# A change to a kernel

A Trainium2 kernel in Tile for eight cores. Each change is traced through the code before it is run; then its result is given, and at the end why.

## The inputs

From the reference program:

~~~python
kernel_name = 'mk_adj_resnorm_d2_adj_r2_95c6bc'
_drawn_inputs = setup_float32
def setup_float32(seed: int=0):
    np.random.seed(seed)
    _w = jnp.asarray
    def _rec_inputs():
        import jax
        import jax.numpy as jnp
        _gk = jax.random.key(0)
        x = -0.0002928 + 1 * jax.random.normal(jax.random.fold_in(_gk, 1), (2048, 512), jnp.float32)
        _a = jax.random.bernoulli(jax.random.fold_in(_gk, 2), 0.00390625, (2048, 2048))
        _a = jnp.logical_or(_a, jnp.swapaxes(_a, -1, -2))
        _a = jnp.logical_or(_a, jnp.eye(2048, dtype=bool))
        _af = _a.astype(jnp.float32)
        adj = _af
        return (x, adj)
    x, adj = _rec_inputs()
    def _L0_gnn_setup():
        import jax, jax.numpy as jnp
        import numpy as np
        N = 2048
        D_IN = 512
        H = 16
        DH = D_IN // H
        ALPHA = 0.2
        MASK_VAL = -65500.0
        key = jax.random.key(0)
        ks = jax.random.split(key, 7)
        x = jax.random.normal(ks[0], (N, D_IN), dtype=jnp.float32)
        adj = jax.random.randint(ks[1], (N, N), 0, 2).astype(jnp.float32)
        s = 1.0 / np.sqrt(D_IN)
        W_seq = jax.random.normal(ks[2], (D_IN, D_IN), dtype=jnp.float32) * s
        a1 = jax.random.normal(ks[3], (DH,), dtype=jnp.float32) / np.sqrt(DH)
        a2 = jax.random.normal(ks[4], (DH,), dtype=jnp.float32) / np.sqrt(DH)
        W_out = jax.random.normal(ks[5], (D_IN, D_IN), dtype=jnp.float32) * s
        b_out = jax.random.normal(ks[6], (D_IN,), dtype=jnp.float32) * 0.01
        return {'x': x, 'adj': adj, 'W_seq': W_seq, 'a1': a1, 'a2': a2, 'W_out': W_out, 'b_out': b_out}
    _L0_gnn_all = _L0_gnn_setup()
    _L0_gnn_in = {k: v for k, v in _L0_gnn_all.items() if k in ('W_seq', 'a1', 'a2', 'W_out', 'b_out')}
    del _L0_gnn_all
    def _L1_gnn_setup():
        import jax, jax.numpy as jnp
        import numpy as np
        N = 4096
        D = 512
        def adjacent_mat(adj):
            adj = adj + jnp.eye(adj.shape[0], dtype=adj.dtype)
            deg = jnp.sum(adj, axis=1)
            dinv = jnp.where(deg > 0, deg ** (-0.5), 0.0).astype(adj.dtype)
            return dinv[:, None] * adj * dinv[None, :]
        key = jax.random.key(0)
        k1, k2 = jax.random.split(key)
        x = jax.random.normal(k1, (N, D), dtype=jnp.float32)
        Coefficient2 = 1e-08 * jnp.ones((N, N), dtype=jnp.float32)
        A = jax.random.uniform(k2, (N, N), dtype=jnp.float32)
        return {'x': x, 'Coefficient2': Coefficient2, 'A': A}
    _L1_gnn_all = _L1_gnn_setup()
    _L1_gnn_in = {k: v for k, v in _L1_gnn_all.items() if k in ()}
    del _L1_gnn_all
    return {'x': x, 'adj': adj, 'L0_gnn_W_seq': _L0_gnn_in['W_seq'], 'L0_gnn_a1': _L0_gnn_in['a1'], 'L0_gnn_a2': _L0_gnn_in['a2'], 'L0_gnn_W_out': _L0_gnn_in['W_out'], 'L0_gnn_b_out': _L0_gnn_in['b_out']}
def setup_float32(seed=0):
    import zlib
    import numpy as np
    out = dict(_drawn_inputs(seed))
    spreads = {}
    factors = {}
    for name, (base, spread) in spreads.items():
        noise = np.random.default_rng([zlib.crc32(name.encode()), seed]).standard_normal(out[name].shape)
        drawn = base * np.exp(spread * noise) if base else spread * noise
        out[name] = jnp.asarray(drawn.astype(out[name].dtype))
    for name, factor in factors.items():
        out[name] = (out[name] * factor).astype(out[name].dtype)
    return out
def setup_inputs():
    return {k: jnp.asarray(v).astype(jnp.bfloat16) for k, v in setup_float32(0).items()}
~~~

## The kernel

This version passes the check below.

~~~python
from concourse import mybir
import concourse.bass as bass
from concourse.masks import make_identity
A = mybir.AluOpType
AF = mybir.ActivationFunctionType
BF = mybir.dt.bfloat16
F32 = mybir.dt.float32
AX = mybir.AxisListType
N, D, H, DH = 2048, 512, 16, 32
NI = 256
CLAMP = 40.0
LIMIT = 40.0
VW = H * (DH + 1)
VS = VW + 2
VR = VS + 2 * H
PATTERN = ("CBAA", "CBDB")
BIG = 2.0 ** 100
def input_shard_spec():
    return {"x": (("core_a", "core_b", "hbm"), None)}
def kernel(tc, ins, outs):
    nc = tc.nc
    x, adj, W, a1, a2, Wo, bo = (ins[k] for k in (
        "x", "adj", "L0_gnn_W_seq", "L0_gnn_a1", "L0_gnn_a2", "L0_gnn_W_out", "L0_gnn_b_out"))
    out = outs[0]
    with (
        tc.sbuf_pool(name="const", bufs=1) as cp,
        tc.sbuf_pool(name="big", bufs=1) as bp,
        tc.sbuf_pool(name="work", bufs=2) as wp,
        tc.sbuf_pool(name="relu", bufs=3) as rp,
        tc.sbuf_pool(name="R", bufs=6) as Rp,
        tc.sbuf_pool(name="exact", bufs=1) as xp,
        tc.psum_pool(name="pu", bufs=6) as pu,
        tc.psum_pool(name="pacc", bufs=1) as pacc,
    ):
        pm = pu
        Wt = bp.tile([128, 4, 512], BF, name="Wt")
        ab = cp.tile([128, 2, DH], BF, name="ab")
        nc.scalar.dma_start(out=ab[:, 0, :], in_=a1[:].partition_broadcast(128))
        nc.scalar.dma_start(out=ab[:, 1, :], in_=a2[:].partition_broadcast(128))
        nc.sync.dma_start(out=Wt[:], in_=W[:, :].rearrange("(t p) f -> p t f", p=128))
        xI = bp.tile([128, 2, 512], BF, name="xI")
        nc.sync.dma_start(out=xI[:], in_=x[:, :].rearrange("(t p) f -> p t f", p=128))
        pid = nc.sync.partition_id()
        arow = bp.tile([128, 2, N], BF, name="arow")
        for t in range(2):
            nc.sync.dma_start(out=arow[:, t, :], in_=adj[bass.ds(pid * NI + t * 128, 128), :])
        U16 = mybir.dt.uint16
        GT = bp.tile([128, 8, NI], BF, name="GT")
        V = bp.tile([128, 2, 8, VR], U16, name="V")
        Z = bp.tile([128, 2, 8, 512], BF, name="Z")
        Y = bp.tile([128, 2, 8, 512], BF, name="Y")
        O = bp.tile([128, 2, 8, 512], BF, name="O")
        ET = mybir.EngineType
        ENGS = {ET.PE, ET.DVE, ET.Activation, ET.Pool}
        with tc.collective(replica_groups=[list(range(8))], shared_outs=[GT[:], V[:], Z[:], Y[:], O[:]], sems=9) as cc:
            sm = cc.sems
            adjT = bp.tile([128, 16, NI], BF, name="adjT")
            warms = []
            SumT = bp.tile([128, 16, NI], BF, name="SumT")
            acl = bp.tile([128, 16, NI], BF, name="acl")
            def warm(n, out=None, rhs=None):
                if out is None:
                    warms.append(pm.tile([128, 512], F32, tag="m", name=f"warm{len(warms)}"))
                    out = warms[-1][:]
                if rhs is None:
                    rhs = zeros[:, 0:out.shape[1]]
                for _ in range(n):
                    nc.tensor.matmul(out, lhsT=zeros[:, 0:128], rhs=rhs, start=True, stop=True)
            def adj_block(t, tt, eng):
                pt = pm.tile([128, 8, 128], BF, tag="m", name=f"at{t}{tt}")
                for c in range(8):
                    nc.tensor.transpose(pt[:, c, :], arow[:, t, (2 * c + tt) * 128:(2 * c + tt + 1) * 128], ident[:])
                dst = adjT[:].rearrange("p (c two) i -> p two c i", two=2)[:, tt, :, t * 128:(t + 1) * 128]
                return eng(dst, pt[:])
            def sums(j4):
                d = nc.vector.tensor_tensor(out=SumT[:, 4 * j4:4 * j4 + 4, :], in0=acl[:, 4 * j4:4 * j4 + 4, :], in1=adjT[:, 4 * j4:4 * j4 + 4, :], op=A.add)
                tc.add_manual_dep(d.ins, last_mask.ins.name, mybir.DependencyInfo(mybir.DependencyClass.Sync, mybir.DependencyReason.DATA), reason="after the attention")
            sched = tc.manual_schedule(engines=ENGS)
            sched.__enter__()
            Wa = cp.tile([128, 4, 2, 128], BF, name="Wa")
            zeros = cp.tile([128, 512], BF, name="zeros")
            nc.vector.memset(zeros[:], 0.0)
            warm(7)
            nc.vector.memset(Wa[:], 0.0)
            ident = cp.tile([128, 128], BF, name="ident")
            make_identity(nc, ident[:])
            ones_bf = cp.tile([128, 128], BF, name="ones_bf")
            nc.vector.memset(ones_bf[:], 1.0)
            mhalf = cp.tile([128, 2], F32, name="mhalf")
            nc.vector.memset(mhalf[:], -0.5)
            degs = cp.tile([128, 2, 2], F32, name="degs")
            nc.vector.memset(degs[:], 1.0)
            Wl = cp.tile([128, 4, 2, H], BF, name="Wl")
            ohs = cp.tile([128, DH], F32, name="ohs")
            nc.vector.tensor_reduce(out=ohs[:], in_=ident[:].rearrange("p (r c) -> p c r", r=4), axis=AX.X, op=A.add)
            neg4 = cp.tile([128, 1], F32, name="neg4")
            nc.vector.tensor_scalar(out=neg4[:], in0=ohs[:, 4:5], scalar1=-1.0, scalar2=None, op0=A.mult)
            nc.vector.memset(neg4[32:64, :], 0.0)
            ohq = cp.tile([128, 4], F32, name="ohq")
            nc.vector.tensor_reduce(out=ohq[:], in_=ident[:].rearrange("p (q c) -> p q c", q=4), axis=AX.X, op=A.add)
            acol = cp.tile([128, 2], F32, name="acol")
            apr = cp.tile([128, 2, DH], F32, name="apr")
            nc.vector.tensor_tensor(out=apr[:], in0=ab[:], in1=ohs[:].unsqueeze(1).to_broadcast([128, 2, DH]), op=A.mult)
            nc.vector.tensor_reduce(out=acol[:], in_=apr[:], axis=AX.X, op=A.add)
            blk = cp.tile([128, 2, 4], BF, name="blk")
            for a in range(2):
                nc.vector.tensor_scalar(out=blk[:, a, :], in0=ohq[:], scalar1=acol[:, a:a + 1], scalar2=None, op0=A.mult)
            WT = bp.tile([128, 4, 512], BF, name="WT")
            for f in range(4):
                pt = pm.tile([128, 512], BF, tag="m", name=f"WTp{f}")
                for k in range(4):
                    nc.tensor.transpose(pt[:, k * 128:(k + 1) * 128], Wt[:, k, f * 128:(f + 1) * 128], ident[:])
                (nc.scalar.copy if f % 2 else nc.vector.tensor_copy)(WT[:, f, :], pt[:])
            xT = bp.tile([128, 4, NI], BF, name="xT")
            for kk in range(2):
                pt = pm.tile([128, 2, 256], BF, tag="m", name=f"xTp{kk}")
                for k in range(2):
                    for t in range(2):
                        nc.tensor.transpose(pt[:, k, t * 128:(t + 1) * 128], xI[:, t, (2 * kk + k) * 128:(2 * kk + k + 1) * 128], ident[:])
                (nc.scalar.copy if kk else nc.vector.tensor_copy)(xT[:, 2 * kk:2 * kk + 2, :], pt[:])
            wa = pm.tile([128, 4, 4, 2, 4], F32, tag="m", name="wa")
            for k in range(4):
                for f in range(4):
                    nc.tensor.matmul(wa[:, k, f].rearrange("p a q -> p (a q)"), lhsT=WT[:, f, k * 128:(k + 1) * 128],
                                     rhs=blk[:].rearrange("p a q -> p (a q)"), start=True, stop=True)
            Wh = Wa[:].rearrange("p k a (r c) -> p k a r c", c=32)[:, :, :, :, 0:4]
            nc.vector.tensor_copy(Wh[:, :, 1], wa[:, :, :, 1, :])
            nc.scalar.copy(Wh[:, :, 0], wa[:, :, :, 0, :])
            for a in (1, 0):
                nc.vector.tensor_tensor(out=Wl[:, :, a, :].rearrange("p k (r q) -> p k r q", q=4), in0=wa[:, :, :, a, :], in1=Wh[:, :, a], op=A.subtract)
            Vown = bp.tile([128, 2, VR], U16, name="Vown")
            nc.gpsimd.memset(Vown[:, :, VW:VS].bitcast(BF), 1.0)
            s1 = cp.tile([128, 2, H], F32, name="s1")
            s2c = cp.tile([128, 2, H], F32, name="s2c")
            Fih = cp.tile([128, 2, H], F32, name="Fih")
            GTown = bp.tile([128, NI], BF, name="GTown")
            CT = bp.tile([128, NI], BF, name="CT")
            def padded(a, dst):
                pt = pm.tile([128, NI], F32, tag="m", name=f"pad{a}")
                for k in range(4):
                    nc.tensor.matmul(pt[:], lhsT=Wa[:, k, a, :], rhs=xT[:, k, :], start=(k == 0), stop=(k == 3))
                nc.scalar.activation(dst, pt[:], AF.Exp, scale=0.8)
            def scores(a):
                scp = pm.tile([128, 2, H], F32, tag="m", name=f"scp{a}")
                for t in range(2):
                    o = scp[:, t, :]
                    for k in range(4):
                        lhsT = xT[:, k, t * 128:(t + 1) * 128]
                        nc.tensor.matmul(o.rearrange("p (r q) -> p r q", q=4), lhsT=lhsT,
                                         rhs=Wa[:, k, a, :].rearrange("p (r c) -> p r c", c=32)[:, :, 0:4], start=(k == 0), stop=False)
                        nc.tensor.matmul(o, lhsT=lhsT, rhs=Wl[:, k, a, :], start=False, stop=(k == 3))
                return scp
            def seq(t):
                ps = pm.tile([128, 512], F32, tag="m", name=f"seq{t}")
                for k in range(4):
                    nc.tensor.matmul(ps[:], lhsT=xT[:, k, t * 128:(t + 1) * 128], rhs=Wt[:, k, :], start=(k == 0), stop=(k == 3))
                Vh = Vown[:, t, 0:VW].bitcast(BF).rearrange("p (h d) -> p h d", h=H)
                nc.scalar.copy(Vh[:, :, DH], Fih[:, t, :])
                nc.vector.tensor_tensor(out=Vh[:, :, 0:DH], in0=ps[:].rearrange("p (h d) -> p h d", h=H),
                                        in1=Fih[:, t, :].unsqueeze(2).to_broadcast([128, H, DH]), op=A.mult)
                cc.remote_dma_broadcast_einops(V[:, t], Vown[:, t], remote_sem=sm[1 + t], repeat="R p f -> S p R f")
            off_edge = bp.tile([128, 2, 2, 4, 128], BF, name="off_edge")
            for t in range(2):
                for tt in range(2):
                    nc.gpsimd.tensor_scalar(out=off_edge[:, t, tt], in0=arow[:, t, :].rearrange("p (c two tt i) -> p c two tt i", two=2, tt=2, i=128)[:, :, 1, tt, :],
                                            scalar1=BIG, scalar2=-BIG, op0=A.mult, op1=A.add)
            padded(1, GTown[:])
            cc.remote_dma_broadcast_einops(GT[:], GTown[:], remote_sem=sm[0], repeat="R p f -> S p R f")
            s2p = scores(1)
            nc.vector.tensor_scalar(out=s2c[:], in0=s2p[:], scalar1=CLAMP, scalar2=-CLAMP, op0=A.min, op1=A.max)
            nc.scalar.activation(Fih[:], s2c[:], AF.Exp, scale=0.2)
            nc.vector.tensor_copy(Vown[:, :, VS:].bitcast(F32), s2p[:])
            padded(0, CT[:])
            seq(0)
            rhsA = bp.tile([128, 4, NI], BF, name="rhsA")
            for q in range(4):
                nc.vector.tensor_scalar(out=rhsA[:, q, :], in0=CT[:], scalar1=ohs[:, q:q + 1], scalar2=neg4[:], op0=A.mult, op1=A.add)
            adj_block(0, 0, nc.scalar.copy)
            seq(1)
            adj_block(0, 1, nc.vector.tensor_copy)
            s1p = scores(0)
            nc.scalar.copy(s1[:], s1p[:])
            cc.wait_inc(sm[0], 16, acquire=[GT[:]])
            for t in range(2):
                cc.wait_inc(sm[1 + t], 16, acquire=[V[:, t]])
            Wot = bp.tile([128, 4, 512], BF, name="Wot")
            brow = cp.tile([1, 512], BF, name="brow")
            x1 = bp.tile([128, 2, 512], F32, name="x1")
            zown = bp.tile([128, 2, 512], BF, name="zown")
            dz = bp.tile([128, 2, 512], F32, name="dz")
            yown = bp.tile([128, 2, 512], BF, name="yown")
            oown = bp.tile([128, 2, 512], BF, name="oown")
            def layernorm(dst, src):
                st = wp.tile([128, 6], F32, tag="st")
                nc.vector.bn_stats(out=st[:], in_=src)
                mv = wp.tile([128, 2], F32, tag="mv")
                nc.vector.bn_aggr(out=mv[:], in_=st[:])
                rs = wp.tile([128, 1], F32, tag="rs")
                nc.vector.tensor_scalar(out=rs[:], in0=mv[:, 1:2], scalar1=1e-5, scalar2=None, op0=A.add)
                nc.gpsimd.tensor_tensor(out=rs[:], in0=rs[:], in1=mhalf[:, 0:1], op=A.pow)
                nc.vector.tensor_scalar(out=dst, in0=src, scalar1=mv[:, 0:1], scalar2=rs[:], op0=A.subtract, op1=A.mult)
            steps = [(t, j) for t in range(2) for j in range(16)]
            accs, Rs, rls, banks = {}, {}, {}, {}
            hns = {}
            def vh(tt, c, h):
                return V[:, tt, c, 0:VW].bitcast(BF)[:, h * 33:h * 33 + 33]
            def rank(s):
                t, j = steps[s]
                tt, c = divmod(j, 8)
                kinds = PATTERN[s % len(PATTERN)]
                banks[s] = [pu.tile([128, 512], F32, tag="m", name=f"u{s}_{r}") for r in range(4)]
                for r in range(4):
                    nc.tensor.matmul(banks[s][r][:].rearrange("p (q i) -> p q i", q=4),
                                     lhsT=GT[32 * r:32 * r + 32, c, tt * 128:(tt + 1) * 128],
                                     rhs=rhsA[32 * r:32 * r + 32, :, t * 128:(t + 1) * 128], start=True, stop=(kinds[r] != "D"))
                for r in range(4):
                    if kinds[r] == "D":
                        nc.tensor.matmul(banks[s][r][:].rearrange("p (q i) -> p q i", q=4), lhsT=off_edge[:, t, tt, c // 2, :],
                                         rhs=ident[:].unsqueeze(1).to_broadcast([128, 4, 128]), start=False, stop=True)
            def mask_of(s):
                t, j = steps[s]
                tt, c = divmod(j, 8)
                return adjT[:, 2 * c + tt, t * 128:(t + 1) * 128]
            def mask4(s, n=4):
                return mask_of(s).unsqueeze(1).to_broadcast([128, n, 128])
            def slot(s, r):
                tiles = Rs[s]
                return tiles[r][:] if r < 2 else tiles[2][:, 4 * (r - 2):4 * (r - 2) + 4, :]
            def weights(s):
                kinds = PATTERN[s % len(PATTERN)]
                Rs[s] = [Rp.tile([128, 4, 128], BF, tag="R0", name=f"R{s}_0"), Rp.tile([128, 4, 128], BF, tag="R1", name=f"R{s}_1"),
                         Rp.tile([128, 8, 128], BF, tag="R2", name=f"R{s}_2")]
                r0 = rp.tile([128, 4, 128], BF, tag="r0", name=f"rl{s}_0")
                r2 = rp.tile([128, 8, 128], BF, tag="r2", name=f"rl{s}_2")
                rls[s] = [r0[:], None, r2[:, 0:4, :], r2[:, 4:8, :], r2]
                for r in range(4):
                    uv = banks[s][r][:].rearrange("p (q i) -> p q i", q=4)
                    if kinds[r] == "B":
                        nc.vector.scalar_tensor_tensor(out=slot(s, r), in0=uv, scalar=1.0 if r == 1 else 0.0, in1=mask4(s), op0=A.max, op1=A.mult)
                    else:
                        nc.scalar.activation(slot(s, r) if kinds[r] == "D" else rls[s][r], uv, AF.Relu)
                        if kinds[r] == "C":
                            nc.gpsimd.tensor_tensor(out=slot(s, r), in0=rls[s][r], in1=mask4(s), op=A.mult)
            def masks(s):
                kinds = PATTERN[s % len(PATTERN)]
                if kinds[2:] == "AA":
                    return nc.vector.tensor_tensor(out=Rs[s][2][:], in0=rls[s][4][:], in1=mask4(s, 8), op=A.mult)
                for r in range(4):
                    if kinds[r] == "A":
                        nc.vector.tensor_tensor(out=slot(s, r), in0=rls[s][r], in1=mask4(s), op=A.mult)
            def new_acc(t):
                if t not in accs:
                    accs[t] = pacc.tile([128, 2, 512], F32, tag="acc", name=f"acc{t}")
                return accs[t]
            def attend(s):
                t, j = steps[s]
                tt, c = divmod(j, 8)
                acc = new_acc(t)
                for k, w in ((0, 132), (1, 265)):
                    nc.tensor.matmul(acc[:, k, 0:w], lhsT=mask_of(s), rhs=V[:, tt, c, k * 264:k * 264 + w].bitcast(BF),
                                     start=(j == 0), stop=False)
                if t == 0 and 4 <= j:
                    for i in range(4 * (j - 4), 4 * (j - 4) + 4):
                        src, half = ((adjT, 1), (acl, 0), (acl, 1))[i // 16]
                        nc.tensor.matmul(acc[:, 0, 264 + half:265 + half], lhsT=src[:, i % 16, half * 128:(half + 1) * 128], rhs=ones_bf[:, 0:1],
                                         start=False, stop=False)
                for h in (4, 5, 6, 7, 8, 9, 10, 11, 12, 13, 14, 15, 0, 1, 2, 3):
                    k, hh = divmod(h, 8)
                    nc.tensor.matmul(acc[:, k, hh * 33:hh * 33 + 33], lhsT=slot(s, h // 4)[:, h % 4, :],
                                     rhs=vh(tt, c, h),
                                     start=False, stop=(j == 15 and h in (15, 3)))
            dinv = cp.tile([128, 2], F32, name="dinv")
            hdinv = cp.tile([128, 2], F32, name="hdinv")
            deg = cp.tile([128, 2], F32, name="deg")
            gpos = cp.tile([128, 2], F32, name="gpos")
            def degrees():
                nc.scalar.activation(deg[:], accs[0][:, 0, 264:266], AF.Copy, bias=1.0, scale=0.5)
                nc.scalar.activation(deg[:, 0:1], accs[0][:, 1, 264:265], AF.Identity, bias=deg[:, 0:1], scale=0.5)
            def degrees2():
                nc.vector.tensor_scalar(out=gpos[:], in0=deg[:], scalar1=0.0, scalar2=None, op0=A.is_gt)
                nc.vector.tensor_scalar(out=deg[:], in0=deg[:], scalar1=1e-30, scalar2=None, op0=A.max)
                nc.gpsimd.tensor_tensor(out=dinv[:], in0=deg[:], in1=mhalf[:], op=A.pow)
            def degrees3():
                nc.vector.tensor_scalar(out=degs[:, :, 0], in0=gpos[:], scalar1=-1e30, scalar2=1e30, op0=A.mult, op1=A.add)
                nc.vector.tensor_tensor(out=degs[:, :, 0], in0=degs[:, :, 0], in1=deg[:], op=A.max)
                nc.vector.tensor_tensor(out=dinv[:], in0=dinv[:], in1=gpos[:], op=A.mult)
                nc.vector.tensor_scalar(out=hdinv[:], in0=dinv[:], scalar1=0.5, scalar2=None, op0=A.mult)
            okc = cp.tile([1, 1], mybir.dt.int32, name="okc")
            big = cp.tile([128, 2], F32, name="big")
            ok = cp.tile([128, 2], BF, name="ok")
            okps = {}
            def guard(k):
                if k == 0:
                    nc.vector.tensor_reduce(out=big[:, 0:1], in_=V[:, :, :, VS:].bitcast(F32), axis=AX.XYZ, op=A.max, apply_absolute_value=True)
                    nc.vector.tensor_reduce(out=big[:, 1:2], in_=s1[:], axis=AX.XY, op=A.max, apply_absolute_value=True)
                elif k == 1:
                    nc.vector.tensor_scalar(out=ok[:], in0=big[:], scalar1=LIMIT, scalar2=None, op0=A.is_le)
                elif k == 2:
                    okps[0] = ps = pm.tile([1, 1], F32, tag="m", name="okps")
                    for i in range(2):
                        nc.tensor.matmul(ps[:], lhsT=ok[:, i:i + 1], rhs=ones_bf[:, 0:1], start=(i == 0), stop=(i == 1))
                    nc.scalar.copy(okc[:], ps[:])
                else:
                    return nc.values_load(okc[0:1, 0:1], min_val=0, max_val=256)
            hids, hTs, es, pss, accs_sb, mvs, rss = {}, {}, {}, {}, {}, {}, {}
            def evac(t):
                accs_sb[t] = a_sb = wp.tile([128, H, DH + 1], F32, tag="accsb", name=f"accsb{t}")
                for b in range(2):
                    nc.scalar.copy(a_sb[:, 8 * b:8 * b + 8, :], accs[t][:, b, 0:264].rearrange("p (h d) -> p h d", h=8))
            def exact(t):
                acc = accs[1]
                id32 = xp.tile([128, 128], F32, name=f"id32{t}", tag="id32")
                nc.vector.tensor_copy(id32[:], ident[:])
                off = xp.tile([128, N], BF, name=f"off{t}", tag="off")
                nc.vector.tensor_scalar(out=off[:], in0=arow[:, t, :], scalar1=-1.0, scalar2=None, op0=A.add)
                for b in range(2):
                    z264 = zeros[:, 0:264]
                    if t == 0:
                        nc.tensor.matmul(acc[:, b, 0:264], lhsT=zeros[:, 0:128], rhs=z264, start=False, stop=True)
                    nc.tensor.matmul(acc[:, b, 0:264], lhsT=zeros[:, 0:128], rhs=z264, start=True, stop=False)
                for h in range(H):
                    u = xp.tile([128, N], F32, name=f"xu{t}{h}", tag="xu")
                    def s2_row(q, n):
                        ps = pm.tile([128, 512], F32, tag="m", name=f"xs{t}{h}{q}{n}")
                        for k in range(4):
                            c, tt = divmod(4 * q + k, 2)
                            nc.tensor.matmul(ps[:, k * 128:(k + 1) * 128],
                                             lhsT=V[:, tt, c, VS + 2 * h:VS + 2 * h + 2].bitcast(F32).to_broadcast([128, 128]), rhs=id32[:],
                                             start=True, stop=True)
                        return ps
                    for q in range(4):
                        nc.vector.tensor_scalar(out=u[:, q * 512:(q + 1) * 512], in0=s2_row(q, 0)[:], scalar1=s1[:, t, h:h + 1], scalar2=None, op0=A.add)
                    nc.vector.scalar_tensor_tensor(out=u[:], in0=u[:], scalar=0.2, in1=u[:], op0=A.mult, op1=A.max)
                    nc.vector.scalar_tensor_tensor(out=u[:], in0=off[:], scalar=65500.0, in1=u[:], op0=A.mult, op1=A.add)
                    mx = wp.tile([128, 1], F32, tag="xm", name=f"xm{t}{h}")
                    nc.vector.tensor_reduce(out=mx[:], in_=u[:], axis=AX.X, op=A.max)
                    nc.vector.tensor_scalar(out=u[:], in0=u[:], scalar1=mx[:], scalar2=None, op0=A.subtract)
                    for q in range(4):
                        f = xp.tile([128, 512], F32, name=f"xf{t}{h}{q}", tag="xf")
                        nc.vector.tensor_scalar(out=f[:], in0=s2_row(q, 1)[:], scalar1=CLAMP, scalar2=-CLAMP, op0=A.min, op1=A.max)
                        uq = u[:, q * 512:(q + 1) * 512]
                        nc.vector.scalar_tensor_tensor(out=uq, in0=f[:], scalar=-0.2, in1=uq, op0=A.mult, op1=A.add)
                    w = [rp.tile([128, 8, 128], BF, tag="r2", name=f"xw{t}{h}{b}") for b in range(2)]
                    for b in range(2):
                        nc.scalar.activation(w[b][:].rearrange("p k i -> p (k i)"), u[:, b * 1024:(b + 1) * 1024], AF.Exp)
                    for q in range(4):
                        pt = pm.tile([128, 4, 128], BF, tag="m", name=f"xt{t}{h}{q}")
                        for k in range(4):
                            nc.tensor.transpose(pt[:, k, :], w[q // 2][:, 4 * (q % 2) + k, :], ident[:])
                        wT = rp.tile([128, 4, 128], BF, tag="r0", name=f"xwT{t}{h}{q}")
                        nc.vector.tensor_copy(wT[:], pt[:])
                        for k in range(4):
                            c, tt = divmod(4 * q + k, 2)
                            nc.tensor.matmul(acc[:, h // 8, (h % 8) * 33:(h % 8) * 33 + 33], lhsT=wT[:, k, :],
                                             rhs=vh(tt, c, h), start=False, stop=(t == 0 and h % 8 == 7 and q == 3 and k == 3))
            def norm(t, psum=False):
                rec = wp.tile([128, H], F32, tag="rec")
                hids[t] = hid = wp.tile([128, H, DH], BF, tag="hid", name=f"hid{t}")
                if not psum:
                    nc.vector.reciprocal(rec[:], accs_sb[t][:, :, DH])
                    nc.vector.tensor_tensor(out=hid[:], in0=accs_sb[t][:, :, 0:DH], in1=rec[:].unsqueeze(2).to_broadcast([128, H, DH]), op=A.mult)
                    return
                for b in range(2):
                    av = accs[1][:, b, 0:264].rearrange("p (h d) -> p h d", h=8)
                    nc.vector.reciprocal(rec[:, 8 * b:8 * b + 8], av[:, :, DH])
                    nc.vector.tensor_tensor(out=hid[:, 8 * b:8 * b + 8, :], in0=av[:, :, 0:DH],
                                            in1=rec[:, 8 * b:8 * b + 8].unsqueeze(2).to_broadcast([128, 8, DH]), op=A.mult)
            def hidT(t):
                hTs[t] = hT = wp.tile([128, 4, 128], BF, tag="hT", name=f"hT{t}")
                hv = hids[t][:].rearrange("p h d -> p (h d)")
                for b in range(2):
                    pt = pm.tile([128, 2, 128], BF, tag="m", name=f"ht{t}{b}")
                    for d in range(2):
                        nc.tensor.transpose(pt[:, d, :], hv[:, (2 * b + d) * 128:(2 * b + d + 1) * 128], ident[:])
                    nc.scalar.copy(hT[:, 2 * b:2 * b + 2, :], pt[:])
            def wout(t, part):
                cols = slice(part * 256, part * 256 + 256)
                ps = pm.tile([128, 256], F32, tag="m", name=f"wo{t}{part}")
                nc.tensor.matmul(ps[:], lhsT=ones_bf[0:1, :], rhs=brow[:, cols], start=True, stop=False)
                for dt in range(4):
                    nc.tensor.matmul(ps[:], lhsT=hTs[t][:, dt, :], rhs=Wot[:, dt, cols], start=False, stop=(dt == 3))
                if part == 0:
                    if t not in es:
                        es[t] = wp.tile([128, 512], F32, tag="e", name=f"e{t}")
                    if t not in accs_sb:
                        accs_sb[t] = wp.tile([128, H, DH + 1], F32, tag="accsb", name=f"accsb{t}")
                    pss[t] = accs_sb[t][:].rearrange("p h d -> p (h d)")[:, 0:512]
                nc.scalar.activation(es[t][:, cols], ps[:], AF.Exp)
                nc.scalar.activation(pss[t][:, cols], ps[:], AF.Relu)
            def resid(t, part):
                e = es[t]
                if part == 0:
                    nc.vector.scalar_tensor_tensor(out=e[:], in0=e[:], scalar=1.0, in1=xI[:, t, :], op0=A.min, op1=A.add)
                elif part == 1:
                    nc.vector.tensor_tensor(out=e[:], in0=pss[t], in1=e[:], op=A.add)
                elif part == 2:
                    st = wp.tile([128, 6], F32, tag="st")
                    nc.vector.bn_stats(out=st[:], in_=e[:])
                    mv = mvs.setdefault(t, None) or wp.tile([128, 2], F32, tag="mv", name=f"mv{t}")
                    mvs[t] = mv
                    nc.vector.bn_aggr(out=mv[:], in_=st[:])
                else:
                    mv = mvs[t]
                    rs = rss.setdefault(t, None) or wp.tile([128, 2], F32, tag="rs2", name=f"rs2_{t}")
                    rss[t] = rs
                    nc.vector.tensor_scalar(out=rs[:], in0=mv[:, 1:2].to_broadcast([128, 2]), scalar1=1e-5, scalar2=None, op0=A.add)
                    nc.vector.tensor_tensor(out=rs[:], in0=rs[:], in1=degs[:, t, :], op=A.mult)
                    nc.gpsimd.tensor_tensor(out=rs[:], in0=rs[:], in1=mhalf[:], op=A.pow)
            def make_z(t):
                e, mv, rs = es[t], mvs[t], rss[t]
                nc.vector.tensor_scalar(out=zown[:, t, :], in0=e[:], scalar1=mv[:, 0:1], scalar2=rs[:, 0:1], op0=A.subtract, op1=A.mult)
            def send_z(t):
                cc.remote_dma_broadcast_einops(Z[:, t], zown[:, t, :], remote_sem=sm[3 + t], repeat="R p f -> S p R f")
            def keep_x1(t):
                e, mv, rs = es[t], mvs[t], rss[t]
                nc.vector.tensor_scalar(out=x1[:, t, :], in0=e[:], scalar1=mv[:, 0:1], scalar2=rs[:, 1:2], op0=A.subtract, op1=A.mult)
                nc.vector.tensor_scalar(out=dz[:, t, :], in0=zown[:, t, :], scalar1=dinv[:, t:t + 1], scalar2=None, op0=A.mult)
            LAG = 5
            for s in range(32):
                rank(s)
                if s >= LAG:
                    attend(s - LAG)
                weights(s)
                if s >= 2:
                    masks(s - 2)
                if s == 2:
                    late = adj_block(1, 0, nc.scalar.copy)
                    for d in (nc.sync.dma_start(out=acl[:], in_=adj[:, bass.ds(pid * NI, NI)].rearrange("(t p) f -> p t f", p=128)),
                              nc.sync.dma_start(out=Wot[:], in_=Wo[:, :].rearrange("(t p) f -> p t f", p=128)),
                              nc.sync.dma_start(out=brow[:], in_=bo[:].unsqueeze(0))):
                        tc.add_manual_dep(d.ins, late.ins.name, mybir.DependencyInfo(mybir.DependencyClass.Sync, mybir.DependencyReason.DATA), reason="late load")
                if s == 3:
                    adj_block(1, 1, nc.scalar.copy)
                if s < 3:
                    warm(4, new_acc(0)[:, 0, 264:512])
                if s == 15 + LAG:
                    degrees()
                if s == 17 + LAG:
                    degrees2()
                if s == 19 + LAG:
                    degrees3()
                if s in (8, 9, 10):
                    guard(s - 8)
                if s == 15 + LAG:
                    evac(0)
                if s == 16 + LAG:
                    norm(0)
                if s == 17 + LAG:
                        hidT(0)
                if s in (18 + LAG, 19 + LAG):
                    wout(0, s - 18 - LAG)
                if 20 + LAG <= s < 24 + LAG:
                    resid(0, s - 20 - LAG)
                if s == 25 + LAG:
                    make_z(0)
                if s == 31:
                    okv = guard(3)
            last_mask = masks(30)
            masks(31)
            sched.__exit__(None, None, None)
            with tc.If(okv < 256, preferred_fallthrough_block=False):
                exact(0)
                norm(0, True)
                hidT(0)
                for part in range(2):
                    wout(0, part)
                for part in range(4):
                    resid(0, part)
                make_z(0)
                exact(1)
                nc.vector.memset(V[:], 0)
                for s in range(32 - LAG, 32):
                    for tile in Rs[s]:
                        nc.gpsimd.memset(tile[:], 0.0)
            with tc.manual_schedule(engines=ENGS):
                send_z(0)
                for s in range(32 - LAG, 32):
                    attend(s)
                keep_x1(0)
                for j4 in range(2):
                    sums(j4)
                norm(1, True)
                for j4 in range(2, 4):
                    sums(j4)
                hidT(1)
                for part in range(2):
                    wout(1, part)
                for part in range(4):
                    resid(1, part)
                make_z(1)
                send_z(1)
                keep_x1(1)
                def propagate(pss, lhs, src, tt):
                    for t in range(2):
                        for r in range(8):
                            nc.tensor.matmul(pss[t][:], lhsT=lhs[:, 2 * r + tt, t * 128:(t + 1) * 128], rhs=src[:, tt, r, :],
                                             start=(tt == 0 and r == 0), stop=(tt == 1 and r == 7))
                ps = [pm.tile([128, 512], F32, tag="m", name=f"y1_{t}") for t in range(2)]
                for tt in range(2):
                    cc.wait_inc(sm[3 + tt], 16, acquire=[Z[:, tt]])
                    propagate(ps, SumT, Z, tt)
                for t in range(2):
                    nc.vector.scalar_tensor_tensor(out=yown[:, t, :], in0=ps[t][:], scalar=hdinv[:, t:t + 1], in1=dz[:, t, :], op0=A.mult, op1=A.add)
                    cc.remote_dma_broadcast_einops(Y[:, t], yown[:, t, :], remote_sem=sm[5 + t], repeat="R p f -> S p R f")
                ps = [pm.tile([128, 512], F32, tag="m", name=f"y2_{t}") for t in range(2)]
                for tt in range(2):
                    cc.wait_inc(sm[5 + tt], 16, acquire=[Y[:, tt]])
                    propagate(ps, adjT, Y, tt)
                for t in range(2):
                    e = wp.tile([128, 512], F32, tag="e", name=f"f{t}")
                    nc.vector.tensor_tensor(out=e[:], in0=ps[t][:], in1=x1[:, t, :], op=A.add)
                    layernorm(oown[:, t, :], e[:])
                    cc.remote_dma_broadcast_einops(O[:, t], oown[:, t, :], remote_sem=sm[7 + t], repeat="R p f -> S p R f")
            for t in range(2):
                cc.wait_inc(sm[7 + t], 16, acquire=[O[:, t]])
        ov = out[:, :].rearrange("(r t p) f -> t p r f", t=2, p=128)
        for t in range(2):
            nc.sync.dma_start(out=ov[t], in_=O[:, t])
~~~

## The check

Each version is built for the chip and then run in the instruction-level simulator with its race detector on. The run must end, and the outputs must be finite and agree with the reference within bounds. A version can fail by a data race, a semaphore race, a deadlock, NaN or inf, wrong values, a read of memory that it has not written, or a refusal by the build. The simulator fills memory that was never written with NaN and refuses most reads of bytes that still belong to an earlier tile. Tile gives a tile its slot at its first write; tiles of one tag take their slots in the order in which the code first writes them, while other ready work may be reordered; a deadlock over slots is found when the kernel is built.

## Change 1, to the kernel above

~~~diff
--- before.py
+++ after.py
@@ -9,6 +9,7 @@
 N, D, H, DH = 2048, 512, 16, 32
 NI = 256
 CLAMP = 40.0
+GMAX = 2.0 ** 46
 LIMIT = 40.0
 VW = H * (DH + 1)
 VS = VW + 2
@@ -52,7 +53,7 @@
         O = bp.tile([128, 2, 8, 512], BF, name="O")
         ET = mybir.EngineType
         ENGS = {ET.PE, ET.DVE, ET.Activation, ET.Pool}
-        with tc.collective(replica_groups=[list(range(8))], shared_outs=[GT[:], V[:], Z[:], Y[:], O[:]], sems=9) as cc:
+        with tc.collective(replica_groups=[list(range(8))], shared_outs=[GT[:], V[:], Z[:], Y[:], O[:]], sems=15) as cc:
             sm = cc.sems
             adjT = bp.tile([128, 16, NI], BF, name="adjT")
             warms = []
@@ -140,6 +141,7 @@
                 for k in range(4):
                     nc.tensor.matmul(pt[:], lhsT=Wa[:, k, a, :], rhs=xT[:, k, :], start=(k == 0), stop=(k == 3))
                 nc.scalar.activation(dst, pt[:], AF.Exp, scale=0.8)
+                nc.vector.tensor_scalar(out=dst, in0=dst, scalar1=GMAX, scalar2=1.0 / GMAX, op0=A.min, op1=A.max)
             def scores(a):
                 scp = pm.tile([128, 2, H], F32, tag="m", name=f"scp{a}")
                 for t in range(2):
@@ -171,6 +173,9 @@
             nc.scalar.activation(Fih[:], s2c[:], AF.Exp, scale=0.2)
             nc.vector.tensor_copy(Vown[:, :, VS:].bitcast(F32), s2p[:])
             padded(0, CT[:])
+            s1p = scores(0)
+            nc.scalar.copy(s1[:], s1p[:])
+            nc.vector.tensor_reduce(out=Vown[:, :, VW + 1].bitcast(BF), in_=s1p[:], axis=AX.X, op=A.max, apply_absolute_value=True)
             seq(0)
             rhsA = bp.tile([128, 4, NI], BF, name="rhsA")
             for q in range(4):
@@ -178,8 +183,6 @@
             adj_block(0, 0, nc.scalar.copy)
             seq(1)
             adj_block(0, 1, nc.vector.tensor_copy)
-            s1p = scores(0)
-            nc.scalar.copy(s1[:], s1p[:])
             cc.wait_inc(sm[0], 16, acquire=[GT[:]])
             for t in range(2):
                 cc.wait_inc(sm[1 + t], 16, acquire=[V[:, t]])
@@ -292,7 +295,7 @@
             def guard(k):
                 if k == 0:
                     nc.vector.tensor_reduce(out=big[:, 0:1], in_=V[:, :, :, VS:].bitcast(F32), axis=AX.XYZ, op=A.max, apply_absolute_value=True)
-                    nc.vector.tensor_reduce(out=big[:, 1:2], in_=s1[:], axis=AX.XY, op=A.max, apply_absolute_value=True)
+                    nc.vector.tensor_reduce(out=big[:, 1:2], in_=V[:, :, :, VW + 1].bitcast(BF), axis=AX.XY, op=A.max, apply_absolute_value=True)
                 elif k == 1:
                     nc.vector.tensor_scalar(out=ok[:], in0=big[:], scalar1=LIMIT, scalar2=None, op0=A.is_le)
                 elif k == 2:
@@ -315,8 +318,6 @@
                 nc.vector.tensor_scalar(out=off[:], in0=arow[:, t, :], scalar1=-1.0, scalar2=None, op0=A.add)
                 for b in range(2):
                     z264 = zeros[:, 0:264]
-                    if t == 0:
-                        nc.tensor.matmul(acc[:, b, 0:264], lhsT=zeros[:, 0:128], rhs=z264, start=False, stop=True)
                     nc.tensor.matmul(acc[:, b, 0:264], lhsT=zeros[:, 0:128], rhs=z264, start=True, stop=False)
                 for h in range(H):
                     u = xp.tile([128, N], F32, name=f"xu{t}{h}", tag="xu")
@@ -352,7 +353,7 @@
                         for k in range(4):
                             c, tt = divmod(4 * q + k, 2)
                             nc.tensor.matmul(acc[:, h // 8, (h % 8) * 33:(h % 8) * 33 + 33], lhsT=wT[:, k, :],
-                                             rhs=vh(tt, c, h), start=False, stop=(t == 0 and h % 8 == 7 and q == 3 and k == 3))
+                                             rhs=vh(tt, c, h), start=False, stop=(h % 8 == 7 and q == 3 and k == 3))
             def norm(t, psum=False):
                 rec = wp.tile([128, H], F32, tag="rec")
                 hids[t] = hid = wp.tile([128, H, DH], BF, tag="hid", name=f"hid{t}")
@@ -409,8 +410,8 @@
             def make_z(t):
                 e, mv, rs = es[t], mvs[t], rss[t]
                 nc.vector.tensor_scalar(out=zown[:, t, :], in0=e[:], scalar1=mv[:, 0:1], scalar2=rs[:, 0:1], op0=A.subtract, op1=A.mult)
-            def send_z(t):
-                cc.remote_dma_broadcast_einops(Z[:, t], zown[:, t, :], remote_sem=sm[3 + t], repeat="R p f -> S p R f")
+            def send_z(t, n=0):
+                cc.remote_dma_broadcast_einops(Z[:, t], zown[:, t, :], remote_sem=sm[3 + t + n], repeat="R p f -> S p R f")
             def keep_x1(t):
                 e, mv, rs = es[t], mvs[t], rss[t]
                 nc.vector.tensor_scalar(out=x1[:, t, :], in0=e[:], scalar1=mv[:, 0:1], scalar2=rs[:, 1:2], op0=A.subtract, op1=A.mult)
@@ -453,66 +454,66 @@
                     resid(0, s - 20 - LAG)
                 if s == 25 + LAG:
                     make_z(0)
-                if s == 31:
-                    okv = guard(3)
             last_mask = masks(30)
             masks(31)
-            sched.__exit__(None, None, None)
-            with tc.If(okv < 256, preferred_fallthrough_block=False):
-                exact(0)
-                norm(0, True)
-                hidT(0)
-                for part in range(2):
-                    wout(0, part)
-                for part in range(4):
-                    resid(0, part)
-                make_z(0)
-                exact(1)
-                nc.vector.memset(V[:], 0)
-                for s in range(32 - LAG, 32):
-                    for tile in Rs[s]:
-                        nc.gpsimd.memset(tile[:], 0.0)
-            with tc.manual_schedule(engines=ENGS):
-                send_z(0)
-                for s in range(32 - LAG, 32):
-                    attend(s)
-                keep_x1(0)
-                for j4 in range(2):
-                    sums(j4)
-                norm(1, True)
-                for j4 in range(2, 4):
-                    sums(j4)
-                hidT(1)
-                for part in range(2):
-                    wout(1, part)
-                for part in range(4):
-                    resid(1, part)
-                make_z(1)
-                send_z(1)
-                keep_x1(1)
-                def propagate(pss, lhs, src, tt):
-                    for t in range(2):
-                        for r in range(8):
-                            nc.tensor.matmul(pss[t][:], lhsT=lhs[:, 2 * r + tt, t * 128:(t + 1) * 128], rhs=src[:, tt, r, :],
-                                             start=(tt == 0 and r == 0), stop=(tt == 1 and r == 7))
-                ps = [pm.tile([128, 512], F32, tag="m", name=f"y1_{t}") for t in range(2)]
+            for s in range(32 - LAG, 32):
+                attend(s)
+            send_z(0)
+            keep_x1(0)
+            norm(1, True)
+            for j4 in range(4):
+                sums(j4)
+            hidT(1)
+            for part in range(2):
+                wout(1, part)
+            for part in range(4):
+                resid(1, part)
+            make_z(1)
+            send_z(1)
+            keep_x1(1)
+            def propagate(pss, lhs, src, tt):
+                for t in range(2):
+                    for r in range(8):
+                        nc.tensor.matmul(pss[t][:], lhsT=lhs[:, 2 * r + tt, t * 128:(t + 1) * 128], rhs=src[:, tt, r, :],
+                                         start=(tt == 0 and r == 0), stop=(tt == 1 and r == 7))
+            def second_layer(sems, n):
+                ps = [pm.tile([128, 512], F32, tag="m", name=f"y1_{n}{t}") for t in range(2)]
                 for tt in range(2):
-                    cc.wait_inc(sm[3 + tt], 16, acquire=[Z[:, tt]])
+                    cc.wait_inc(sems[tt], 16, acquire=[Z[:, tt]])
                     propagate(ps, SumT, Z, tt)
                 for t in range(2):
                     nc.vector.scalar_tensor_tensor(out=yown[:, t, :], in0=ps[t][:], scalar=hdinv[:, t:t + 1], in1=dz[:, t, :], op0=A.mult, op1=A.add)
-                    cc.remote_dma_broadcast_einops(Y[:, t], yown[:, t, :], remote_sem=sm[5 + t], repeat="R p f -> S p R f")
-                ps = [pm.tile([128, 512], F32, tag="m", name=f"y2_{t}") for t in range(2)]
+                    cc.remote_dma_broadcast_einops(Y[:, t], yown[:, t, :], remote_sem=sems[2 + t], repeat="R p f -> S p R f")
+                ps = [pm.tile([128, 512], F32, tag="m", name=f"y2_{n}{t}") for t in range(2)]
                 for tt in range(2):
-                    cc.wait_inc(sm[5 + tt], 16, acquire=[Y[:, tt]])
+                    cc.wait_inc(sems[2 + tt], 16, acquire=[Y[:, tt]])
                     propagate(ps, adjT, Y, tt)
                 for t in range(2):
-                    e = wp.tile([128, 512], F32, tag="e", name=f"f{t}")
+                    e = es[t]
                     nc.vector.tensor_tensor(out=e[:], in0=ps[t][:], in1=x1[:, t, :], op=A.add)
                     layernorm(oown[:, t, :], e[:])
-                    cc.remote_dma_broadcast_einops(O[:, t], oown[:, t, :], remote_sem=sm[7 + t], repeat="R p f -> S p R f")
+                    cc.remote_dma_broadcast_einops(O[:, t], oown[:, t, :], remote_sem=sems[4 + t], repeat="R p f -> S p R f")
+            second_layer(sm[3:9], 0)
+            okv = guard(3)
+            sched.__exit__(None, None, None)
             for t in range(2):
                 cc.wait_inc(sm[7 + t], 16, acquire=[O[:, t]])
+            with tc.If(okv < 256, preferred_fallthrough_block=False):
+                accs[1] = pacc.tile([128, 2, 512], F32, tag="acc", name="accx")
+                for t in range(2):
+                    exact(t)
+                    norm(t, True)
+                    hidT(t)
+                    for part in range(2):
+                        wout(t, part)
+                    for part in range(4):
+                        resid(t, part)
+                    make_z(t)
+                    send_z(t, 6)
+                    keep_x1(t)
+                second_layer(sm[9:15], 1)
+                for t in range(2):
+                    cc.wait_inc(sm[13 + t], 16, acquire=[O[:, t]])
         ov = out[:, :].rearrange("(r t p) f -> t p r f", t=2, p=128)
         for t in range(2):
             nc.sync.dma_start(out=ov[t], in_=O[:, t])
~~~

### Trace

1. Hunks in order.
 - `GMAX = 2.0 ** 46`: a constant.
 - `sems=15`: `sm[9]` to `sm[14]` are added.
 - `padded`: a vector clamp in place on `GTown` or `CT` (bf16).
 - `scores(0)` moves ahead of `seq(0)`, and a `tensor_reduce` writes column `VW + 1` of `Vown`; PSUM tag "m".
 - `guard(0)`: `big[:, 1:2]` is now reduced from `V[:, :, :, VW + 1]`.
 - `exact`: the closing matmul for t=0 goes, and the stop flag now holds for both t.
 - `send_z` gains a semaphore offset `n`.
 - The tail: `attend`, the rest of the layer and `second_layer(sm[3:9], 0)` run before the `If`. `f{t}` of tag "e" becomes `es[t]`. The `If` then redoes both row tiles with a new `accx`, sends on `sm[9..14]`, and waits for O again.

2. Clamp. `nc.scalar.activation(dst, pt[:], AF.Exp, scale=0.8)` writes `dst`, then `tensor_scalar` reads and writes the same bf16 SBUF range with equal shapes, and the remote send of `GTown` comes after both in code. Does it alter ordinary values? 2^46 is about exp(31.9), so only scores past 39.8 in magnitude meet it. In the arithmetic alone, an infinity from Exp would become 2^46. This closes at `op0=A.min, op1=A.max`.

3. Column `VW + 1`. VW = 16*33 = 528, VS = 530, so the column is 529. Who reads it in the attention? `V[:, tt, c, k * 264:k * 264 + w]` with k=1, w=265 covers 264 to 528, and k=0 with w=132 covers 0 to 131. Column 529 is read by no matmul; `vh` stops at 527. Score columns begin at 530.

4. Who writes column 529, and when? `nc.gpsimd.memset(Vown[:, :, VW:VS].bitcast(BF), 1.0)` first, then the reduction of `s1p` [128, 2, 16] over X to [128, 2]. Tile tracks this write-after-write across engines. `seq(0)` and `seq(1)` send `Vown[:, t]` later in code, so both sent halves hold it. The reduction has one PSUM input and an SBUF output of 2-byte elements, whose bitcast keeps the element size. Its operation is a maximum, so nothing is accumulated in bf16; rounding only moves the 40 limit slightly. It closes, apart from an unseen builder check on a bf16 reduction output.

5. `scores(0)` earlier takes a "m" tile (6 buffers) with inputs `xT`, `Wa`, `Wl`, all written earlier. Its readers, the scalar copy into `s1` and the vector reduction, follow at once, so the slot comes back. Two engines reading one bank are ordered by Tile's bank tracking.

6. Guard. `V[:, :, :, VW + 1]` is [128, 2, 8], reduced over XY to [128, 1]. V is whole after `cc.wait_inc(sm[1 + t], 16, ...)`. Every core sees all scores from all cores, so every core gets the same `okv`. That matters because the `If` now contains sends and waits; a disagreement would leave one core waiting. This question closes on the broadcast of the s1 maxima.

7. PSUM in the tail. `attend(31)` stops both banks of `acc1` at h in (15, 3), and `norm(1, True)` reads it before the `If`. `accx` takes the single "acc" slot only afterwards, and nothing reads `acc1` later, because `accs[1]` is rebound. In `exact`, each bank starts with `start=True` and stops at h=7 (bank 0) and h=15 (bank 1); for t=1 the start comes after `norm(0, True)` has read. The removed closing matmul is no longer needed because `attend(31)` has already stopped both banks.

8. Semaphores. `second_layer(sm[3:9], 0)` uses 3..8: Z on `sems[0..1]`, Y on `sems[2..3]`, O on `sems[4..5]`, i.e. `sm[7]`, `sm[8]`, which the printed waits match. In the `If`, `send_z(t, 6)` uses `sm[9]`, `sm[10]`, then 11, 12 and 13, 14. Each receives one set of increments. Can a fast core overwrite Z while a slow core still reads it? A core enters the `If` only after O has arrived from all eight, and each sender of O has finished its Z and Y reads by data dependence. This closes.

9. Tiles that live across the `If`. The `If` calls `wout`, `resid`, `make_z`, `keep_x1`, which reuse dictionary entries: `es[t]`, `accs_sb[t]`, `mvs[t]`, `rss[t]`. For each, what else shares the tag between the first use and the `If`?
 - "e", 2 buffers: e0, e1 only, since `f{t}` became `es[t]`. No third tile.
 - "accsb", 2 buffers: accsb0 and accsb1. No third.
 - "rs2", 2 buffers: rs2_0 and rs2_1. No third.
 - "hid", "hT", "rec", "st": fresh tiles at each call, with no old one used later.
 - "mv", 2 buffers: `resid(t, 2)` makes mv0 and mv1, and `layernorm` also has `mv = wp.tile([128, 2], F32, tag="mv")`.

10. Following "mv". Order of first writes: mv0 at s=27 (`20 + LAG <= s`, part 2), mv1 in `resid(1, 2)`, then in `second_layer(sm[3:9], 0)` two calls of `layernorm`, the third and fourth tiles of the tag. Work pool `wp` has `bufs=2`, so the third needs mv0 or mv1 released.

11. When are these released? In the `If`, `resid(0, 2)` runs `mv = mvs.setdefault(t, None) or wp.tile(...)`. `mvs[0]` is already mv0, so no new tile is made: `nc.vector.bn_aggr(out=mv[:], in_=st[:])` writes mv0 again, and `resid(0, 3)`, `make_z(0)`, `keep_x1(0)` read it. The same holds for mv1 with t=1. A tile's release depends on all of its accessors, so mv0 and mv1 stay held through the `If`.

12. Does the `If` wait on the layernorm? It comes after `second_layer(sm[3:9], 0)` in code, and before it stand `cc.wait_inc(sm[7 + t], 16, acquire=[O[:, t]])`, met by sends of `oown`, which the layernorm writes. Thus the layernorm's `mv` waits for a release of mv0 or mv1, that release waits for the body of the `If`, and the body waits behind the layernorm. That is a cycle with no other slot in the tag. Could the unexecuted branch escape it? The slots are assigned when the kernel is built, whether or not the branch is taken at run time.

13. Did the earlier code have this shape? There, `layernorm` ran after the `If` and after `keep_x1(1)`, the last user of mv1, so mv0 and mv1 were free by then. The move reverses that order. The "e" tag was given the needed treatment by `e = es[t]`; "mv" was not.

14. Remaining places. `sums` keeps its dependency on `last_mask`. `dz`, `x1`, `zown` are single-buffer tiles named once and written again in the `If` after their readers. `okc` is written at s=10, long before `guard(3)`.

15. Weighing. Arithmetic, semaphores and PSUM groups close. The "mv" cycle is certain on every schedule and is met when the kernel is built; the only earlier rival would be a builder refusal of the bf16 maximum output or of collective calls in an `If`, for which no printed line speaks. The forecast is a deadlock over the two "mv" slots.

Verdict before the run: it deadlocks (chance of passing: 4 in 100).

### Result

The version deadlocked.

~~~text
concourse.bass_interp.DeadlockException: Deadlock detected!
Tile mv_1826 (needed by I-1827, InstBNStatsAggregate from kernel.py::200) is waiting for a slot of tag 'mv' (without tag= or offset=, a tile's tag is its name) of pool 'work' (bufs=2); all of that tag's slots are held by mv0_1447, mv1_1737.
If the tiles on a line above must be live at the same time, raise bufs= for their tag or give some of them another tag.
Core 0, ins I-1829, InstTensorScalarPtr from kernel.py::202 deadlocked waiting for instruction I-1827, InstBNStatsAggregate from kernel.py::200 to complete in instruction I-1829
Core 0, ins I-1830, InstTensorTensor from kernel.py::203 deadlocked waiting for instruction I-1829, InstTensorScalarPtr from kernel.py::202 to complete in instruction I-1830
Core 0, ins I-1831, InstTensorScalarPtr from kernel.py::204 deadlocked waiting for instruction I-1830, InstTensorTensor from kernel.py::203 to complete in instruction I-1831
Core 0, ins I-1831, InstTensorScalarPtr from kernel.py::204 deadlocked waiting for instruction I-1827, InstBNStatsAggregate from kernel.py::200 to complete in instruction I-1831
Core 0, ins I-1831, InstTensorScalarPtr from kernel.py::204 deadlocked waiting for instruction I-1829, InstTensorScalarPtr from kernel.py::202 to start in instruction I-1831
Core 0, ins I-1832, InstRemoteDMABroadcastHostgenTriggerAnt from kernel.py::495 deadlocked waiting for instruction I-1831, InstTensorScalarPtr from kernel.py::204 to complete in instruction I-1832
Core 0, ins I-1832, InstRemoteDMABroadcastHostgenTriggerAnt from kernel.py::495 deadlocked waiting for instruction I-1830, InstTensorTensor from kernel.py::203 to start in instruction I-1832
Core 0, ins I-1833, InstTensorTensor from kernel.py::493 deadlocked waiting for instruction I-1831, InstTensorScalarPtr from kernel.py::204 to start in instruction I-1833
[cut]
~~~

## Trying a fix

Steps 9 to 12 already found this fault. `mv_1826` is the tile that `layernorm` takes for its `bn_aggr`, I-1827, in the first `second_layer`; `mv0_1447` and `mv1_1737` are `mvs[0]` and `mvs[1]`, kept for the `If`. Passing `mvs[t]` in removes the third tile.

~~~diff
--- before.py
+++ after.py
@@ -194,8 +194,7 @@
             yown = bp.tile([128, 2, 512], BF, name="yown")
             oown = bp.tile([128, 2, 512], BF, name="oown")
-            def layernorm(dst, src):
+            def layernorm(dst, src, mv):
                 st = wp.tile([128, 6], F32, tag="st")
                 nc.vector.bn_stats(out=st[:], in_=src)
-                mv = wp.tile([128, 2], F32, tag="mv")
                 nc.vector.bn_aggr(out=mv[:], in_=st[:])
                 rs = wp.tile([128, 1], F32, tag="rs")
@@ -492,5 +491,5 @@
                     e = es[t]
                     nc.vector.tensor_tensor(out=e[:], in0=ps[t][:], in1=x1[:, t, :], op=A.add)
-                    layernorm(oown[:, t, :], e[:])
+                    layernorm(oown[:, t, :], e[:], mvs[t])
                     cc.remote_dma_broadcast_einops(O[:, t], oown[:, t, :], remote_sem=sems[4 + t], repeat="R p f -> S p R f")
             second_layer(sm[3:9], 0)
~~~

Tag "mv" keeps two tiles for its two buffers, and no space is added. `keep_x1(t)` reads `mvs[t]` before `layernorm` overwrites it, and `resid(t, 2)` rewrites it inside the `If`, so no value is lost. The other tags reused there fit their buffers. The remaining risk is what the deadlock hid: sends inside the arm, and remote writes of Z, Y and O that must follow the peers' earlier reads and writes. Chance of passing: 72 in 100.

The patched version passed the check.

The run confirms that two "mv" tiles suffice; it was not run on a chip. The patch removes the third tile and adds no new ordering: `layernorm` already follows `keep_x1(t)` through `x1`, and `resid` in the branch already follows `layernorm` through `es[t]`. The result does not say whether the branch was taken, so its second sends of Z, Y and O are not shown to have run.

## Why change 1 failed

The deciding rule is that a tile is released only after all its accessors. An accessor inside an `If` counts when the slots are assigned, whether or not the branch is taken.

In the first kernel the same tag was safe because `layernorm` ran after the `If` and after `keep_x1(1)`, the last use of mv1.

On a chip. The build stops while the instructions are being ordered, so no program exists and nothing reaches a chip.

The trace in hindsight. The forecast was right; steps 9 to 11 decided it, by counting a third tile on two slots whose tiles live into the branch.

Step 8 is false: "A core enters the `If` only after O has arrived from all eight". `cc.wait_inc` by default holds no engine, and the branch body has no local access of O before its own sends. Z is protected otherwise: `wout` rewrites `es[t]` only after `layernorm` has read it, which needs Y from all eight, sent after their Z reads.

Step 12 leans on the same mistake, "before it stand" the waits. The shared `es[t]`, which `wout` rewrites, and `oown` do hold the branch behind `layernorm`. Its cycle stands.

The builder doubts in steps 4 and 15, a bf16 maximum output and collective calls in an `If`, are settled for the build, since the patched version passed with both.

To carry over. When a block that allocates from a shared tag moves ahead of code that still uses earlier tiles of that tag, inside a conditional or not, count the tiles still live at that point against `bufs`, tag by tag.
